# Rescheduling the early batch statistics: statistics bank of batch 2, per-batch slot offsets, and prologue order on PE, DVE and Pool

A Trainium2 kernel in raw Bass, reviewed for correctness before it was run.

## The reference

~~~python
import numpy as np
import jax
import jax.numpy as jnp
def _softmax(x, axis=-1):
    return jax.nn.softmax(x, axis=axis)
def _gelu(x):
    return jax.nn.gelu(x, approximate=True)
def _silu(x):
    return jax.nn.silu(x)
def _sigmoid(x):
    return jax.nn.sigmoid(x)
def _layernorm(x, axis=-1, eps=1e-05):
    m = jnp.mean(x, axis=axis, keepdims=True)
    v = jnp.var(x, axis=axis, keepdims=True)
    return (x - m) / jnp.sqrt(v + eps)
def _scatter_add(tgt, idx, src, axis=0):
    return tgt.at[idx].add(src)
def _segment_sum(src, seg, n):
    return jax.ops.segment_sum(src, seg, n)
kernel_name = 'mk_conv_preact_d1_conv_nhwc16_r2_6c1e6b'
def setup_inputs(seed: int=0):
    np.random.seed(seed)
    _w = jnp.asarray
    def _rec_inputs():
        import jax
        import jax.numpy as jnp
        _gk = jax.random.key(seed)
        x = -0.0002928 + 1 * jax.random.normal(jax.random.fold_in(_gk, 1), (8, 256, 32, 16), jnp.float32)
        return x
    x = _rec_inputs()
    def _L0_conv_setup():
        import jax, jax.numpy as jnp
        import numpy as np
        B, S, C_IN, M = (8, 256, 32, 16)
        C_OUT, N_HEADS = (32, 8)
        C_H = C_OUT * N_HEADS
        def _mv_linear(x, W, b):
            return jnp.einsum('oc,bscm->bsom', W, x) + b[None, None, :, None]
        key = jax.random.key(seed)
        ks = jax.random.split(key, 9)
        scale = 0.02
        return {'x': jax.random.normal(ks[0], (B, S, C_IN, M), dtype=jnp.float32), 'Wq': jax.random.normal(ks[1], (C_H, C_IN), dtype=jnp.float32) * scale, 'bq': jnp.zeros((C_H,), dtype=jnp.float32), 'Wk': jax.random.normal(ks[2], (C_H, C_IN), dtype=jnp.float32) * scale, 'bk': jnp.zeros((C_H,), dtype=jnp.float32), 'Wv': jax.random.normal(ks[3], (C_H, C_IN), dtype=jnp.float32) * scale, 'bv': jnp.zeros((C_H,), dtype=jnp.float32), 'Wo': jax.random.normal(ks[4], (C_OUT, C_H), dtype=jnp.float32) * scale, 'bo': jnp.zeros((C_OUT,), dtype=jnp.float32)}
    _L0_conv_all = _L0_conv_setup()
    _L0_conv_in = {k: v for k, v in _L0_conv_all.items() if k in ('Wq', 'bq', 'Wk', 'bk', 'Wv', 'bv', 'Wo', 'bo')}
    del _L0_conv_all
    return {'x': x, 'L0_conv_Wq': _L0_conv_in['Wq'], 'L0_conv_bq': _L0_conv_in['bq'], 'L0_conv_Wk': _L0_conv_in['Wk'], 'L0_conv_bk': _L0_conv_in['bk'], 'L0_conv_Wv': _L0_conv_in['Wv'], 'L0_conv_bv': _L0_conv_in['bv'], 'L0_conv_Wo': _L0_conv_in['Wo'], 'L0_conv_bo': _L0_conv_in['bo']}
def reference(x, L0_conv_Wq, L0_conv_bq, L0_conv_Wk, L0_conv_bk, L0_conv_Wv, L0_conv_bv, L0_conv_Wo, L0_conv_bo):
    import jax
    import jax.numpy as jnp
    def _L0_conv_ref(x, Wq, bq, Wk, bk, Wv, bv, Wo, bo):
        import jax, jax.numpy as jnp
        import numpy as np
        B, S, C_IN, M = (8, 256, 32, 16)
        C_OUT, N_HEADS = (32, 8)
        C_H = C_OUT * N_HEADS
        def _mv_linear(x, W, b):
            return jnp.einsum('oc,bscm->bsom', W, x) + b[None, None, :, None]
        Q = _mv_linear(x, Wq, bq)
        K = _mv_linear(x, Wk, bk)
        V = _mv_linear(x, Wv, bv)
        Vp = jnp.transpose(V, (0, 3, 1, 2))
        Kt = jnp.transpose(K, (0, 3, 1, 2))
        Qp = jnp.transpose(Q, (0, 3, 2, 1))
        QK = Qp @ Kt
        A = jax.nn.softmax(QK, axis=-1)
        out = jnp.einsum('bmcC,bmsC->bsCm', A, Vp)
        return _mv_linear(out, Wo, bo)
    def _gn(v, G=8, eps=1e-05):
        B_, H_, W_, C_ = v.shape
        g = v.reshape(B_, H_, W_, G, C_ // G)
        m = jnp.mean(g, axis=(1, 2, 4), keepdims=True)
        s = jnp.var(g, axis=(1, 2, 4), keepdims=True)
        return ((g - m) / jnp.sqrt(s + eps)).reshape(v.shape)
    def _ln_c(v, eps=1e-06):
        m = jnp.mean(v, axis=-1, keepdims=True)
        s = jnp.var(v, axis=-1, keepdims=True)
        return (v - m) / jnp.sqrt(s + eps)
    def _ln_t(v, eps=1e-05):
        m = jnp.mean(v, axis=-1, keepdims=True)
        s = jnp.var(v, axis=-1, keepdims=True)
        return (v - m) / jnp.sqrt(s + eps)
    def _to_tokens(v):
        B_, H_, W_, C_ = v.shape
        return v.reshape(B_, H_ * W_, C_)
    def _from_tokens(t, like):
        return t.reshape(like.shape)
    x = x + _L0_conv_ref(_gn(x), L0_conv_Wq, L0_conv_bq, L0_conv_Wk, L0_conv_bk, L0_conv_Wv, L0_conv_bv, L0_conv_Wo, L0_conv_bo)
    return x
_drawn_inputs = setup_inputs
def setup_inputs(seed=0):
    import zlib
    import numpy as np
    out = dict(_drawn_inputs(seed))
    spreads = {'L0_conv_bq': (0.0, 0.388),
     'L0_conv_bk': (0.0, 0.338),
     'L0_conv_bv': (0.0, 0.1),
     'L0_conv_bo': (0.0, 0.1)}
    factors = {'L0_conv_Wq': 8.0, 'L0_conv_Wk': 3.111}
    for name, (base, spread) in spreads.items():
        noise = np.random.default_rng([zlib.crc32(name.encode()), seed]).standard_normal(out[name].shape)
        drawn = base * np.exp(spread * noise) if base else spread * noise
        out[name] = jnp.asarray(drawn.astype(out[name].dtype))
    for name, factor in factors.items():
        out[name] = (out[name] * factor).astype(out[name].dtype)
    return out
~~~

## The kernel before

This version passed the check below.

~~~python
import numpy as np
from contextlib import ExitStack
import concourse.bass as bass
from concourse import mybir
B, S, C, M = 8, 256, 32, 16
CH = 256
G = 8
P = 128
Q = P // C
T = M // Q
SC = S // P
HC = CH // P
PER_GROUP = S * C * (M // G)
EPS = 1e-5
NP = 3
ST = NP * (C + 1)
DIAG = 0
SAME = DIAG + C
MEAN = SAME + P
PICK = MEAN + 2 * P
ONES = PICK + M
LOMASK = ONES + C
OWN = LOMASK + 1
PAIR = OWN + Q
NCONST = PAIR + 2
ANCHOR = {2: 5, 3: 20, **{j: M * (j - 2) + 3 for j in range(4, B)}}
CHAIN = dict(
    sum_rows=-19, mean=-16, gram=-11, variance=-6, t01_product=0, tb_product=3, t23_product=4,
    sum_groups=-18, read_mean=-15, read_gram=-9, sum_diagonal=-8, read_variance=-5,
    read_t0=1, read_t1=2, read_tb=4, read_t2=5, read_t3=6,
)
STATISTICS = ("sum_rows", "mean", "gram", "variance", "sum_groups", "read_mean", "read_gram", "sum_diagonal",
              "read_variance")
OUT = dict(read_acc=3, a_columns=4, read_a=6, weights=12, read_weights=14,
           y01_product=11, read_y01=12, y23_product=15)
OUT_LAST = dict(read_acc=3, a_columns=4, read_a=5, weights=8, read_weights=10,
                y01_product=1, read_y01=3, y23_product=2, read_y23=4,
                y01_second=12, read_y01_second=13, y23_second=13, read_y23_second=14)
def due(step, slot):
    for j, anchor in ANCHOR.items():
        if slot == anchor + CHAIN[step] and not (j == 2 and step in STATISTICS):
            return j
    return None
def shape_constants():
    p = np.arange(P)
    k = np.zeros((P, NCONST), np.float32)
    k[p, DIAG + p % C] = 1.0
    k[:, SAME:SAME + P] = (p[:, None] // (2 * C) == p[None, :] // (2 * C)) / PER_GROUP
    for hf in range(2):
        rows = (p // C) % 2 == hf
        k[rows, MEAN + hf * P:MEAN + (hf + 1) * P] = -1.0 / (PER_GROUP * C)
    for m in range(M):
        k[C * (m % Q) + m // Q, PICK + m] = 1.0
    k[:, ONES:ONES + C] = 1.0
    k[1:2 * C:2, LOMASK] = -1.0
    k[NP * C + 1, LOMASK] = -1.0
    k[p, OWN + p // C] = 1.0
    k[p, PAIR + p // (2 * C)] = 1.0
    return k
def build(nc, x_rows, x_cols, wq_stack, wk_rep, bk_rep, wv, wo, bv, bo_rep, consts, y_cols):
    f32 = mybir.dt.float32
    f32r = mybir.dt.float32r
    ALU = mybir.AluOpType
    ACT = mybir.ActivationFunctionType
    AX = mybir.AxisListType
    NS = 4
    NE = 2 * Q
    LEAD = 1
    AHEAD = 3
    ctx = ExitStack()
    with ctx:
        def sb(name, shape, dt=f32):
            return ctx.enter_context(nc.sbuf_tensor(name, shape, dt))
        def bank(name):
            return ctx.enter_context(nc.psum_tensor(name, [P, 512], f32))
        def sem(name):
            return ctx.enter_context(nc.semaphore(name))
        k_sb = sb("k_sb", [P, NCONST])
        wq_raw = sb("wq_raw", [ST, CH])
        wq_hi = sb("wq_hi", [ST, CH], f32r)
        wq_st = sb("wq_st", [ST, CH], f32r)
        wk_sb = sb("wk_sb", [P, CH])
        bk_sb = sb("bk_sb", [P, CH])
        wv_sb = sb("wv_sb", [P, HC, C])
        wo_sb = sb("wo_sb", [P, HC, C])
        wobv = sb("wobv", [P, HC, C])
        bv_sb = sb("bv_sb", [P, HC])
        bo_sb = sb("bo_sb", [P, 1])
        rows_all = sb("rows_all", [P, 1])
        half = sb("half", [P, T])
        xs = sb("xs", [P, B, SC, M, C])
        xT = sb("xT", [P, B, T, S])
        xc = sb("xc", [P, SC, M, C + 1])
        xcT = sb("xcT", [P, 2, T, S])
        part = sb("part", [P, G // 2])
        nm = sb("nm", [P, G])
        nm_own = sb("nm_own", [P, T, 2])
        nmT = sb("nmT", [P, B, T])
        gram = sb("gram", [P, T, C + 1])
        gdiag = sb("gdiag", [P, T, C])
        trace = sb("trace", [P, T])
        vare = sb("vare", [P, T])
        rs2 = sb("rs2", [P, T])
        rs = sb("rs", [P, B, T])
        gnorm = sb("gnorm", [P, T, C])
        ssum = sb("ssum", [P, T])
        sblk = sb("sblk", [P, 2, Q, T])
        t_sb = sb("t_sb", [P, 2, T + 1, CH])
        t_parts = sb("t_parts", [P, 2, 2, T + 1, CH], f32r)
        stack = sb("stack", [ST, 2, Q, T, CH], f32r)
        negmax = sb("negmax", [P, NS, HC])
        rowsum = sb("rowsum", [P, NE // Q, Q, HC])
        e_sb = sb("e_sb", [P, NE, HC, CH])
        recip = sb("recip", [P, T, Q, HC, C])
        a_sb = sb("a_sb", [P, CH])
        aT = sb("aT", [P, HC, M])
        ws = sb("ws", [P, HC, T, Q, C])
        wn = sb("wn", [P, T, C])
        wf = sb("wf", [P, 2, T, C])
        beff = sb("beff", [P, 2, T])
        yb = sb("yb", [P, 2, T, S])
        s_bank = [bank(f"s_bank{i}") for i in range(NS)]
        acc = bank("acc")
        bx = bank("bx")
        by = bank("by")
        bz = bank("bz")
        k_loaded = sem("k_loaded")
        w_loaded = sem("w_loaded")
        xs_loaded = [sem(f"xs_loaded{j}") for j in range(B)]
        xT_loaded = [sem(f"xT_loaded{j}") for j in range(B)]
        set_zeros = sem("set_zeros")
        set_pool = sem("set_pool")
        set_dve = sem("set_dve")
        part_mm = sem("part_mm")
        part_done = sem("part_done")
        mean_mm = sem("mean_mm")
        mean_done = sem("mean_done")
        nm_own_done = sem("nm_own_done")
        mean_cols_done = sem("mean_cols_done")
        centred = sem("centred")
        centred_by_dve = sem("centred_by_dve")
        gram_mm = sem("gram_mm")
        gram_done = sem("gram_done")
        diag_done = sem("diag_done")
        trace_done = sem("trace_done")
        var_mm = sem("var_mm")
        vare_done = sem("vare_done")
        rs_done = sem("rs_done")
        rs2_done = sem("rs2_done")
        gnorm_done = sem("gnorm_done")
        ssum_done = sem("ssum_done")
        sblk_done = sem("sblk_done")
        t01_mm = sem("t01_mm")
        t23_mm = sem("t23_mm")
        tb_mm = sem("tb_mm")
        t01_done = sem("t01_done")
        t23_done = sem("t23_done")
        tb_done = sem("tb_done")
        hi_done = sem("hi_done")
        parts_done = sem("parts_done")
        stacked = [[sem(f"stacked{side}_{q}") for q in range(Q)] for side in range(2)]
        bias_stacked = [sem(f"bias_stacked{side}") for side in range(2)]
        scores = sem("scores")
        maxed = sem("maxed")
        exped = sem("exped")
        inverted = sem("inverted")
        summed = sem("summed")
        acc_read = sem("acc_read")
        a_mm = sem("a_mm")
        a_done = sem("a_done")
        ws_done = sem("ws_done")
        xcT_done = sem("xcT_done")
        w_mm = sem("w_mm")
        wn_done = sem("wn_done")
        wf_done = sem("wf_done")
        beff_done = sem("beff_done")
        y01_mm = sem("y01_mm")
        y23_mm = sem("y23_mm")
        y01_read = sem("y01_read")
        y23_read = sem("y23_read")
        y_stored = [sem(f"y_stored{side}") for side in range(2)]
        def after(eng, s, count):
            if count > 0:
                eng.wait_ge(s, count)
        def rows_of(eng, j):
            eng.wait_ge(xs_loaded[j], 16)
            return xs[:, j]
        def stat_bank(j):
            return {1: s_bank[2], 2: s_bank[3]}.get(j, bx)
        def t23_bank(j):
            return {0: s_bank[0], 1: s_bank[1]}.get(j, bz)
        def y23_bank(j):
            return bx if j >= B - 3 else bz
        diag_m = k_sb[:, DIAG:DIAG + C]
        same_m = k_sb[:, SAME:SAME + P]
        pick_m = k_sb[:, PICK:PICK + M]
        own_m = k_sb[:, OWN:OWN + Q]
        pair_m = k_sb[:, PAIR:PAIR + 2]
        ones_m = k_sb[:, ONES:ONES + C]
        block = ctx.enter_context(nc.Block())
        @block.sync
        def _(sp):
            def load_rows(j):
                sp.dma_start(xs[:, j], x_rows[j]).then_inc(xs_loaded[j], 16)
            def load_cols(j):
                sp.dma_start(xT[:, j], x_cols[j]).then_inc(xT_loaded[j], 16)
            def stack_up(j):
                side = j % 2
                after(sp, scores, M * (j - 1))
                sp.wait_ge(hi_done, j + 1)
                def high(q):
                    part = t_parts[C * q:C * q + C, side, 0, None, 0:T, :].to_broadcast([C, 2, T, CH])
                    sp.dma_start(stack[0:2 * C, side, q, :, :].bitcast(f32), part.bitcast(f32)
                                 ).then_inc(stacked[side][q], 16)
                def low(q):
                    sp.dma_start(stack[2 * C:3 * C, side, q, :, :].bitcast(f32),
                                 t_parts[C * q:C * q + C, side, 1, 0:T, :].bitcast(f32)).then_inc(stacked[side][q], 16)
                def bias(part):
                    dst = stack[NP * C:NP * C + 2, side] if part == 0 else stack[NP * C + 2:ST, side]
                    src = t_parts[0:2 * M, side, 0, T, :] if part == 0 else t_parts[0:M, side, 1, T, :]
                    sp.dma_start(dst.bitcast(f32), src.bitcast(f32)).then_inc(bias_stacked[side], 16)
                if j == 0:
                    high(0)
                    bias(0)
                    sp.wait_ge(parts_done, 1)
                    low(0)
                    bias(1)
                    for q in range(1, Q):
                        high(q)
                        low(q)
                else:
                    for q in range(Q):
                        high(q)
                    bias(0)
                    sp.wait_ge(parts_done, j + 1)
                    bias(1)
                    for q in range(Q):
                        low(q)
            def store(j):
                sp.wait_ge(y01_read, j + 1)
                sp.wait_ge(y23_read, j + 1)
                sp.dma_start(y_cols[j], yb[:, j % 2]).then_inc(y_stored[j % 2], 16)
            for j in range(4):
                load_rows(j)
            stack_up(0)
            stack_up(1)
            load_cols(0)
            for b in range(B):
                if b >= 3:
                    store(b - 3)
                if b + 4 < B:
                    load_rows(b + 4)
                if b + 1 < B:
                    load_cols(b + 1)
                if b + 2 < B:
                    stack_up(b + 2)
            store(B - 3)
            store(B - 2)
            for h, done in enumerate((y01_read, y23_read)):
                sp.wait_ge(done, B)
                sp.dma_start(y_cols[B - 1, :, 2 * h:2 * h + 2, :], yb[:, (B - 1) % 2, 2 * h:2 * h + 2, :]
                             ).then_inc(y_stored[(B - 1) % 2], 16)
            sp.wait_ge(y_stored[B % 2], 16 * (B // 2))
            sp.wait_ge(y_stored[(B - 1) % 2], 16 * (B // 2 + 1))
        @block.tensor
        def _(pe):
            def sum_rows(j):
                src = rows_of(pe, j)
                dst = stat_bank(j)
                if j >= 3:
                    pe.wait_ge(vare_done, j)
                for ch in range(SC):
                    for hf in range(2):
                        k = 2 * ch + hf
                        mm = nc.tensor.matmul(dst[C * k:C * k + C, 0:CH], ones_m,
                                              src[:, ch, 8 * hf:8 * hf + 8, :].rearrange("p m c -> p (m c)"),
                                              start=True, stop=True)
                mm.then_inc(part_mm, 1)
            def mean(j):
                pe.wait_ge(part_done, j + 1)
                dst = stat_bank(j)
                for hf in range(2):
                    mm = nc.tensor.matmul(dst[:, 4 * hf:4 * hf + 4], k_sb[:, MEAN + P * hf:MEAN + P * hf + P],
                                          part[:, :], start=True, stop=True)
                mm.then_inc(mean_mm, 1)
            def gram_of(j):
                pe.wait_ge(mean_done, j + 1)
                pe.wait_ge(centred, j + 1)
                if j == 0:
                    pe.wait_ge(centred_by_dve, 1)
                    pe.wait_ge(set_zeros, 1)
                dst = stat_bank(j)
                for t in range(T):
                    for ch in range(SC):
                        for q in range(Q):
                            mm = nc.tensor.matmul(dst[C * q:C * q + C, (C + 1) * t:(C + 1) * (t + 1)],
                                                  xc[:, ch, Q * t + q, 0:C], xc[:, ch, Q * t + q, :],
                                                  start=(ch == 0), stop=(ch == SC - 1))
                mm.then_inc(gram_mm, 1)
            def variance(j):
                pe.wait_ge(gram_done, j + 1)
                pe.wait_ge(trace_done, j + 1)
                nc.tensor.matmul(stat_bank(j)[:, 0:T], same_m, trace[:, :], start=True, stop=True).then_inc(var_mm, 1)
            def t_product(j, first, done, dst):
                pe.wait_ge(gnorm_done, j + 1)
                if first == 0:
                    after(pe, t01_done, j)
                    after(pe, t23_done, j)
                    after(pe, y23_read, j - 4)
                elif dst is bz:
                    pe.wait_ge(t01_done, j + 1)
                for i in range(2):
                    for q in range(Q):
                        rows = slice(C * q, C * q + C)
                        mm = nc.tensor.matmul(dst[rows, CH * i:CH * i + CH], gnorm[rows, first + i, :],
                                              wk_sb[rows, :], start=True, stop=True)
                mm.then_inc(done, 1)
            def tb_product(j):
                pe.wait_ge(sblk_done, j + 1)
                after(pe, tb_done, j)
                after(pe, a_done, j - 2)
                nc.tensor.matmul(by[0:2 * M, 0:CH], sblk[:, :, :, :].rearrange("p k q t -> p (k q t)"), wk_sb[:, :],
                                 start=True, stop=True).then_inc(tb_mm, 1)
            def score(b, p):
                side = b % 2
                pe.wait_ge(stacked[side][p % Q], 32 * (b // 2 + 1))
                pe.wait_ge(bias_stacked[side], 32 * (b // 2 + 1))
                n = M * b + p
                if n == 1:
                    pe.wait_ge(t23_done, 2)
                if n in (2, 3):
                    pe.wait_ge(vare_done, n)
                after(pe, exped, n - NS + 1)
                for h in range(HC):
                    mm = nc.tensor.matmul(s_bank[p % NS][:, CH * h:CH * h + CH], wq_st[:, P * h:P * h + P],
                                          stack[:, side, p % Q, p // Q, :], start=True, stop=True)
                mm.then_inc(scores, 1)
            def column_sums(b, t, h):
                if h == 0:
                    pe.wait_ge(inverted, T * b + t + 1)
                    if t == 0:
                        after(pe, acc_read, b)
                for q in range(Q):
                    mm = nc.tensor.matmul(acc[C * q:C * q + C, 0:CH], recip[:, t, q, h, :],
                                          e_sb[:, (Q * t + q) % NE, h, :],
                                          start=(t == 0 and h == 0), stop=(t == T - 1 and h == HC - 1))
                if h == HC - 1:
                    mm.then_inc(summed, 1)
            def a_columns(j):
                pe.wait_ge(acc_read, j + 1)
                pe.wait_ge(tb_done, min(j + 3, B))
                after(pe, beff_done, j)
                for h in range(HC):
                    mm = nc.tensor.matmul(by[:, M * h:M * h + M], a_sb[:, P * h:P * h + P], pick_m,
                                          start=True, stop=True)
                mm.then_inc(a_mm, 1)
            def weights(j):
                pe.wait_ge(ws_done, j + 1)
                pe.wait_ge(a_done, j + 1)
                pe.wait_ge(tb_done, min(j + 4, B))
                for h in range(HC):
                    for q in range(Q):
                        nc.tensor.matmul(by[C * q:C * q + C, 0:T * C], wv_sb[:, h, :], ws[:, h, :, q, :],
                                         start=(h == 0), stop=(h == HC - 1))
                for h in range(HC):
                    for q in range(Q):
                        a_q = aT[:, h, :].rearrange("p (t q) -> p t q", q=Q)[:, :, q]
                        mm = nc.tensor.matmul(by[C * q:C * q + C, P:P + T], wobv[:, h, :], a_q,
                                              start=(h == 0), stop=(h == HC - 1))
                mm.then_inc(w_mm, 1)
            def y_product(j, first, done):
                pe.wait_ge(wf_done, j + 1)
                pe.wait_ge(xcT_done, j + 1)
                dst = bz if first == 0 else y23_bank(j)
                pe.wait_ge(t23_done, min(j + 5, B) if j < B - 3 else B)
                after(pe, y01_read, j)
                after(pe, y23_read, j)
                if first == 2 and dst is bz:
                    pe.wait_ge(y01_read, j + 1)
                if dst is bx:
                    pe.wait_ge(vare_done, B)
                for i in range(2):
                    for q in range(Q):
                        rows = slice(C * q, C * q + C)
                        mm = nc.tensor.matmul(dst[rows, S * i:S * i + S], wf[rows, j % 2, first + i, :],
                                              xcT[rows, j % 2, first + i, :], start=True, stop=True)
                mm.then_inc(done, 1)
            def element(b):
                last = b == B - 1
                at = OUT_LAST if last else OUT
                for p in range(M):
                    slot = M * b + p
                    if p + AHEAD < M:
                        score(b, p + AHEAD)
                    elif not last:
                        score(b + 1, p + AHEAD - M)
                    if (j := due("sum_rows", slot)) is not None:
                        sum_rows(j)
                    if slot >= Q + 1 and p % Q in (1, 2):
                        n = (slot - Q - 1) // Q
                        column_sums(n // T, n % T, p % Q - 1)
                    if b >= 1 and p == at["a_columns"]:
                        a_columns(b - 1)
                    if (j := due("mean", slot)) is not None:
                        mean(j)
                    if (j := due("t01_product", slot)) is not None:
                        t_product(j, 0, t01_mm, bz)
                    if (j := due("tb_product", slot)) is not None:
                        tb_product(j)
                    if (j := due("t23_product", slot)) is not None:
                        t_product(j, 2, t23_mm, bz)
                    if (j := due("gram", slot)) is not None:
                        gram_of(j)
                    if b >= 1 and p == at["weights"]:
                        weights(b - 1)
                    if b >= 2 and p == at["y01_product"]:
                        y_product(b - 2, 0, y01_mm)
                    if (j := due("variance", slot)) is not None:
                        variance(j)
                    if b >= 2 and p == at["y23_product"]:
                        y_product(b - 2, 2, y23_mm)
                    if last and p == at["y01_second"]:
                        y_product(b - 1, 0, y01_mm)
                    if last and p == at["y23_second"]:
                        y_product(b - 1, 2, y23_mm)
            pe.wait_ge(k_loaded, 16)
            sum_rows(0)
            mean(0)
            sum_rows(1)
            gram_of(0)
            mean(1)
            variance(0)
            sum_rows(2)
            pe.wait_ge(w_loaded, 16 * 7)
            t_product(0, 0, t01_mm, bz)
            tb_product(0)
            t_product(0, 2, t23_mm, t23_bank(0))
            gram_of(1)
            variance(1)
            mean(2)
            t_product(1, 0, t01_mm, bz)
            tb_product(1)
            t_product(1, 2, t23_mm, t23_bank(1))
            gram_of(2)
            variance(2)
            pe.wait_ge(set_dve, 2)
            for p in range(AHEAD):
                score(0, p)
            for b in range(B):
                element(b)
            for h in range(HC):
                column_sums(B - 1, T - 1, h)
            a_columns(B - 1)
            weights(B - 1)
            y_product(B - 1, 0, y01_mm)
            y_product(B - 1, 2, y23_mm)
        @block.vector
        def _(dve):
            def sum_groups(j):
                dve.wait_ge(part_mm, j + 1)
                after(dve, mean_mm, j)
                nc.vector.tensor_reduce(part[:, :], stat_bank(j)[:, 0:CH].rearrange("p (g e) -> p g e", g=G // 2),
                                        op=ALU.add, axis=AX.X).then_inc(part_done, 1)
            def read_mean(j):
                dve.wait_ge(mean_mm, j + 1)
                after(dve, centred, j)
                after(dve, nm_own_done, j)
                nc.vector.tensor_copy(nm[:, :], stat_bank(j)[:, 0:G]).then_inc(mean_done, 1)
            def read_gram(j):
                dve.wait_ge(gram_mm, j + 1)
                after(dve, sblk_done, j)
                nc.vector.tensor_copy(gram[:, :, :].rearrange("p t c -> p (t c)"),
                                      stat_bank(j)[:, 0:T * (C + 1)]).then_inc(gram_done, 1)
            def sum_diagonal(j):
                dve.wait_ge(diag_done, j + 1)
                nc.vector.tensor_reduce(trace[:, :], gdiag[:, :, :], op=ALU.add, axis=AX.X).then_inc(trace_done, 1)
            def read_variance(j):
                dve.wait_ge(var_mm, j + 1)
                after(dve, rs_done, j)
                nc.vector.tensor_scalar(vare[:, :], stat_bank(j)[:, 0:T], EPS, None, ALU.add).then_inc(vare_done, 1)
            def read_t(j, t):
                dve.wait_ge(t01_mm if t < 2 else t23_mm, j + 1)
                dve.wait_ge(ssum_done, j + 1)
                after(dve, parts_done, j - 1)
                src = bz if t < 2 else t23_bank(j)
                mm = nc.vector.scalar_tensor_tensor(t_sb[:, j % 2, t, :], bk_sb[:, :], ssum[:, t:t + 1],
                                                    src[:, CH * (t % 2):CH * (t % 2) + CH], ALU.mult, ALU.add)
                if t % 2 == 1:
                    mm.then_inc(t01_done if t < 2 else t23_done, 1)
            def read_tb(j):
                dve.wait_ge(tb_mm, j + 1)
                after(dve, parts_done, j - 1)
                nc.vector.scalar_tensor_tensor(t_sb[0:2 * M, j % 2, T, :], bk_sb[0:2 * M, :], rows_all[0:2 * M, :],
                                               by[0:2 * M, 0:CH], ALU.mult, ALU.add).then_inc(tb_done, 1)
            def maximum(b, p):
                dve.wait_ge(scores, M * b + p + 1)
                nc.vector.tensor_reduce(negmax[:, p % NS, :],
                                        s_bank[p % NS][:, :].rearrange("p (h n) -> p h n", h=HC),
                                        op=ALU.max, axis=AX.X, negate=True).then_inc(maxed, 1)
            def invert(b, t):
                dve.wait_ge(exped, M * b + Q * (t + 1))
                nc.vector.reciprocal(recip[:, t, :, :, t], rowsum[:, t % 2, :, :]).then_inc(inverted, 1)
            def read_acc(j):
                dve.wait_ge(summed, T * (j + 1))
                after(dve, a_mm, j)
                nc.vector.tensor_copy(a_sb[:, :], acc[:, 0:CH]).then_inc(acc_read, 1)
            def read_a(j):
                dve.wait_ge(a_mm, j + 1)
                after(dve, w_mm, j)
                nc.vector.tensor_copy(aT[:, :, :].rearrange("p h m -> p (h m)"),
                                      by[:, 0:HC * M]).then_inc(a_done, 1)
            def read_weights(j):
                dve.wait_ge(w_mm, j + 1)
                dve.wait_ge(rs_done, j + 1)
                after(dve, wf_done, j)
                nc.vector.tensor_tensor(wn[:, :, :], by[:, 0:T * C].rearrange("p (t c) -> p t c", t=T),
                                        rs[:, j, :, None].to_broadcast([P, T, C]), ALU.mult).then_inc(wn_done, 1)
            def read_bias(j):
                dve.wait_ge(w_mm, j + 1)
                dve.wait_ge(mean_cols_done, j + 1)
                after(dve, y01_read, j - 1)
                after(dve, y23_read, j - 1)
                nc.vector.scalar_tensor_tensor(beff[:, j % 2, :], by[:, P:P + T], bo_sb[:, :], nmT[:, j, :],
                                               ALU.add, ALU.subtract).then_inc(beff_done, 1)
            def read_y23(j):
                dve.wait_ge(y23_mm, j + 1)
                dve.wait_ge(beff_done, j + 1)
                after(dve, y_stored[j % 2], 16 * (j // 2))
                nc.vector.tensor_tensor(yb[:, j % 2, 2:4, :],
                                        y23_bank(j)[:, :].rearrange("p (i s) -> p i s", i=2),
                                        beff[:, j % 2, 2:4, None].to_broadcast([P, 2, S]), ALU.add
                                        ).then_inc(y23_read, 1)
            def element(b):
                last = b == B - 1
                at = OUT_LAST if last else OUT
                for p in range(M):
                    slot = M * b + p
                    if p + LEAD < M:
                        maximum(b, p + LEAD)
                    elif not last:
                        maximum(b + 1, p + LEAD - M)
                    if slot >= Q + 1 and p % Q == 1:
                        n = (slot - Q - 1) // Q
                        invert(n // T, n % T)
                    if b >= 3 and p == 0:
                        read_y23(b - 3)
                    if (j := due("sum_groups", slot)) is not None:
                        sum_groups(j)
                    if b >= 1 and p == at["read_acc"]:
                        read_acc(b - 1)
                    if (j := due("read_t0", slot)) is not None:
                        read_t(j, 0)
                    if (j := due("read_mean", slot)) is not None:
                        read_mean(j)
                    if (j := due("read_t1", slot)) is not None:
                        read_t(j, 1)
                    if b >= 1 and p == at["read_a"]:
                        read_a(b - 1)
                    if (j := due("read_tb", slot)) is not None:
                        read_tb(j)
                    if (j := due("read_t2", slot)) is not None:
                        read_t(j, 2)
                    if (j := due("read_t3", slot)) is not None:
                        read_t(j, 3)
                    if (j := due("read_gram", slot)) is not None:
                        read_gram(j)
                    if (j := due("sum_diagonal", slot)) is not None:
                        sum_diagonal(j)
                    if (j := due("read_variance", slot)) is not None:
                        read_variance(j)
                    if b >= 1 and p == at["read_weights"]:
                        read_weights(b - 1)
                        read_bias(b - 1)
                    if last and p == at["read_y23"]:
                        read_y23(b - 2)
                    if last and p == at["read_y23_second"]:
                        read_y23(b - 1)
            def centre_first():
                dve.wait_ge(mean_done, 1)
                shift = nm[:, :, None, None].to_broadcast([P, G, M // G, C])
                nc.vector.tensor_tensor(xc[:, 0, :, 0:C].rearrange("p (g k) c -> p g k c", g=G),
                                        xs[:, 0, 0].rearrange("p (g k) c -> p g k c", g=G), shift, ALU.add
                                        ).then_inc(centred_by_dve, 1)
            def split_wq():
                dve.wait_ge(w_loaded, 16 * 7)
                nc.vector.tensor_copy(wq_hi[:, :], wq_raw[:, :]).then_inc(set_dve, 1)
                dve.wait_ge(set_dve, 1)
                nc.vector.scalar_tensor_tensor(wq_st[:, :], wq_hi[:, :].bitcast(f32),
                                               k_sb[0:ST, LOMASK:LOMASK + 1], wq_raw[:, :], ALU.mult, ALU.add
                                               ).then_inc(set_dve, 1)
            def diagonal_first():
                dve.wait_ge(gram_mm, 1)
                nc.vector.tensor_tensor(gdiag[:, :, :], bx[:, 0:T * (C + 1)].rearrange("p (t c) -> p t c", t=T)[:, :, 0:C],
                                        diag_m[:, None, :].to_broadcast([P, T, C]), ALU.mult
                                        ).then_inc(diag_done, 1)
            def scaled_first():
                dve.wait_ge(vare_done, 1)
                nc.vector.reciprocal(rs2[:, :], vare[:, :]).then_inc(rs2_done, 1)
                dve.wait_ge(rs2_done, 1)
                nc.vector.tensor_tensor(gnorm[:, :, :], gram[:, :, 0:C], rs2[:, :, None].to_broadcast([P, T, C]),
                                        ALU.mult).then_inc(gnorm_done, 1)
            def parts_first():
                dve.wait_ge(t23_done, 1)
                dve.wait_ge(tb_done, 1)
                nc.vector.tensor_copy(t_parts[:, 0, 0].rearrange("p t n -> p (t n)"),
                                      t_sb[:, 0].rearrange("p t n -> p (t n)")).then_inc(hi_done, 1)
                dve.wait_ge(hi_done, 1)
                nc.vector.tensor_tensor(t_parts[:, 0, 1], t_sb[:, 0], t_parts[:, 0, 0].bitcast(f32), ALU.subtract
                                        ).then_inc(parts_done, 1)
            dve.wait_ge(k_loaded, 16)
            sum_groups(0)
            read_mean(0)
            centre_first()
            sum_groups(1)
            diagonal_first()
            read_gram(0)
            sum_diagonal(0)
            read_variance(0)
            scaled_first()
            read_mean(1)
            dve.wait_ge(set_pool, 1)
            read_t(0, 0)
            read_t(0, 1)
            read_tb(0)
            read_t(0, 2)
            read_t(0, 3)
            parts_first()
            split_wq()
            read_gram(1)
            sum_diagonal(1)
            read_variance(1)
            sum_groups(2)
            read_mean(2)
            read_t(1, 0)
            read_t(1, 1)
            read_tb(1)
            read_t(1, 2)
            read_t(1, 3)
            read_gram(2)
            sum_diagonal(2)
            read_variance(2)
            for p in range(LEAD):
                maximum(0, p)
            for b in range(B):
                element(b)
            def scale_wo_last(j):
                dve.wait_ge(a_done, j + 1)
                dve.wait_ge(w_mm, j)
                nc.vector.tensor_tensor(ws[:, :, :, :, :].rearrange("p h t q c -> p h (t q) c"),
                                        wo_sb[:, :, None, :].to_broadcast([P, HC, M, C]),
                                        aT[:, :, :, None].to_broadcast([P, HC, M, C]), ALU.mult
                                        ).then_inc(ws_done, 1)
            def add_identity_last(j):
                dve.wait_ge(wn_done, j + 1)
                nc.vector.tensor_tensor(wf[:, j % 2], wn[:, :, :], diag_m[:, None, :].to_broadcast([P, T, C]),
                                        ALU.add).then_inc(wf_done, 1)
            invert(B - 1, T - 1)
            read_acc(B - 1)
            read_a(B - 1)
            scale_wo_last(B - 1)
            read_weights(B - 1)
            add_identity_last(B - 1)
            read_bias(B - 1)
            read_y23(B - 1)
        @block.scalar
        def _(act):
            def exponentials(b, p):
                n = M * b + p
                act.wait_ge(maxed, n + 1)
                if p % Q == 0:
                    after(act, summed, T * b + p // Q - 1)
                for h in range(HC):
                    last = nc.scalar.activation(e_sb[:, p % NE, h, :], s_bank[p % NS][:, CH * h:CH * h + CH],
                                                ACT.Exp, bias=negmax[:, p % NS, h:h + 1],
                                                accum_out=rowsum[:, p // Q % 2, p % Q, h:h + 1])
                last.then_inc(exped, 1)
            def read_y01(j):
                act.wait_ge(y01_mm, j + 1)
                act.wait_ge(beff_done, j + 1)
                after(act, y_stored[j % 2], 16 * (j // 2))
                for i in range(2):
                    last = nc.scalar.activation(yb[:, j % 2, i, :], bz[:, S * i:S * i + S], ACT.Identity,
                                                bias=beff[:, j % 2, i:i + 1])
                last.then_inc(y01_read, 1)
            def element(b):
                last = b == B - 1
                at = OUT_LAST if last else OUT
                for p in range(M):
                    exponentials(b, p)
                    if b >= 2 and p == at["read_y01"]:
                        read_y01(b - 2)
                    if last and p == at["read_y01_second"]:
                        read_y01(b - 1)
            act.dma_start(k_sb[:, :], consts).then_inc(k_loaded, 16)
            for dst, src in ((wk_sb, wk_rep), (wq_raw, wq_stack), (bk_sb, bk_rep),
                             (bv_sb, bv), (bo_sb, bo_rep)):
                act.dma_start(dst[:, :], src).then_inc(w_loaded, 16)
            for dst, src in ((wo_sb, wo), (wv_sb, wv)):
                act.dma_start(dst[:, :, :], src.rearrange("(h p) c -> p h c", p=P)).then_inc(w_loaded, 16)
            nc.scalar.preload_act_table(ACT.Exp)
            for b in range(B):
                element(b)
            read_y01(B - 1)
        @block.gpsimd
        def _(pool):
            def centre_rows(j, chunks=range(SC)):
                pool.wait_ge(mean_done, j + 1)
                src = rows_of(pool, j)
                after(pool, gram_mm, j)
                for ch in chunks:
                    shift = nm[:, :, None, None].to_broadcast([P, G, M // G, C])
                    last = nc.gpsimd.tensor_tensor(
                        xc[:, ch, :, 0:C].rearrange("p (g k) c -> p g k c", g=G),
                        src[:, ch, :, :].rearrange("p (g k) c -> p g k c", g=G), shift, ALU.add)
                last.then_inc(centred, 1)
            def column_means(j):
                after(pool, mean_cols_done, j)
                nc.gpsimd.tensor_tensor(nm_own[:, :, :], nm[:, :].rearrange("p (t k) -> p t k", k=2),
                                        pair_m[:, None, :].to_broadcast([P, T, 2]), ALU.mult).then_inc(nm_own_done, 1)
                pool.wait_ge(nm_own_done, j + 1)
                nc.gpsimd.tensor_tensor(nmT[:, j, :], nm_own[:, :, 0], nm_own[:, :, 1], ALU.add
                                        ).then_inc(mean_cols_done, 1)
            def diagonal(j):
                pool.wait_ge(gram_done, j + 1)
                after(pool, trace_done, j)
                nc.gpsimd.tensor_tensor(gdiag[:, :, :], gram[:, :, 0:C],
                                        diag_m[:, None, :].to_broadcast([P, T, C]), ALU.mult
                                        ).then_inc(diag_done, 1)
            def power(j):
                pool.wait_ge(vare_done, j + 1)
                nc.gpsimd.tensor_tensor(rs[:, j, :], vare[:, :], half[:, :], ALU.pow).then_inc(rs_done, 1)
            def scaled_gram(j):
                pool.wait_ge(rs_done, j + 1)
                nc.gpsimd.tensor_tensor(rs2[:, :], rs[:, j, :], rs[:, j, :], ALU.mult).then_inc(rs2_done, 1)
                pool.wait_ge(rs2_done, j + 1)
                after(pool, t23_mm, j)
                nc.gpsimd.tensor_tensor(gnorm[:, :, :], gram[:, :, 0:C],
                                        rs2[:, :, None].to_broadcast([P, T, C]), ALU.mult).then_inc(gnorm_done, 1)
            def scaled_sums(j):
                pool.wait_ge(rs_done, j + 1)
                after(pool, tb_mm, j)
                after(pool, t23_done, j)
                nc.gpsimd.tensor_tensor(ssum[:, :], gram[:, :, C], rs[:, j, :], ALU.mult).then_inc(ssum_done, 1)
                pool.wait_ge(ssum_done, j + 1)
                nc.gpsimd.tensor_tensor(sblk[:, :, :, :], ssum[:, None, None, :].to_broadcast([P, 2, Q, T]),
                                        own_m[:, None, :, None].to_broadcast([P, 2, Q, T]), ALU.mult
                                        ).then_inc(sblk_done, 1)
            def high_part(j):
                pool.wait_ge(t23_done, j + 1)
                pool.wait_ge(tb_done, j + 1)
                nc.gpsimd.tensor_copy(t_parts[:, j % 2, 0].rearrange("p t n -> p (t n)"),
                                      t_sb[:, j % 2].rearrange("p t n -> p (t n)")).then_inc(hi_done, 1)
            def low_part(j):
                pool.wait_ge(hi_done, j + 1)
                nc.gpsimd.tensor_tensor(t_parts[:, j % 2, 1], t_sb[:, j % 2], t_parts[:, j % 2, 0].bitcast(f32),
                                        ALU.subtract).then_inc(parts_done, 1)
            def centre_cols(j):
                pool.wait_ge(xT_loaded[j], 16)
                pool.wait_ge(mean_cols_done, j + 1)
                after(pool, y23_mm, j - 1)
                nc.gpsimd.tensor_tensor(xcT[:, j % 2], xT[:, j], nmT[:, j, :, None].to_broadcast([P, T, S]), ALU.add
                                        ).then_inc(xcT_done, 1)
            def scale_wo(j):
                pool.wait_ge(a_done, j + 1)
                after(pool, w_mm, j)
                nc.gpsimd.tensor_tensor(ws[:, :, :, :, :].rearrange("p h t q c -> p h (t q) c"),
                                        wo_sb[:, :, None, :].to_broadcast([P, HC, M, C]),
                                        aT[:, :, :, None].to_broadcast([P, HC, M, C]), ALU.mult
                                        ).then_inc(ws_done, 1)
            def add_identity(j):
                pool.wait_ge(wn_done, j + 1)
                after(pool, y23_mm, j - 1)
                nc.gpsimd.tensor_tensor(wf[:, j % 2], wn[:, :, :], diag_m[:, None, :].to_broadcast([P, T, C]),
                                        ALU.add).then_inc(wf_done, 1)
            nc.gpsimd.memset(half[:, :], -0.5)
            nc.gpsimd.memset(rows_all[:, :], float(S))
            nc.gpsimd.memset(t_sb[:, :, T, :], 0.0)
            nc.gpsimd.memset(xc[:, :, :, C:C + 1], 1.0).then_inc(set_zeros, 1)
            nc.gpsimd.memset(recip[:, :, :, :, :], 0.0).then_inc(set_zeros, 1)
            centre_rows(0, chunks=(1,))
            column_means(0)
            centre_rows(1)
            column_means(1)
            power(0)
            scaled_sums(0)
            pool.wait_ge(w_loaded, 16 * 7)
            for h in range(HC):
                last = nc.gpsimd.tensor_scalar(wobv[:, h], wo_sb[:, h, :], bv_sb[:, h:h + 1], 0.0, ALU.mult, ALU.add)
            last.then_inc(set_pool, 1)
            diagonal(1)
            power(1)
            scaled_gram(1)
            scaled_sums(1)
            centre_rows(2)
            column_means(2)
            diagonal(2)
            high_part(1)
            low_part(1)
            power(2)
            scaled_gram(2)
            scaled_sums(2)
            def element(b):
                if b >= 1:
                    centre_cols(b - 1)
                if b + 3 < B:
                    centre_rows(b + 3)
                    column_means(b + 3)
                if b >= 1:
                    scale_wo(b - 1)
                if b + 3 < B:
                    diagonal(b + 3)
                if b + 2 < B:
                    high_part(b + 2)
                    low_part(b + 2)
                if b + 3 < B:
                    power(b + 3)
                    scaled_gram(b + 3)
                    scaled_sums(b + 3)
                if b >= 1:
                    add_identity(b - 1)
                if b == B - 1:
                    centre_cols(b)
            for b in range(B):
                element(b)
def kernel(x, L0_conv_Wq, L0_conv_bq, L0_conv_Wk, L0_conv_bk, L0_conv_Wv, L0_conv_bv, L0_conv_Wo, L0_conv_bo):
    import concourse.bacc as bacc
    from concourse.bass_utils import run_bass_kernel_spmd
    x, wq, bq, wk, bk, wv, bv, wo, bo = (np.asarray(a) for a in (
        x, L0_conv_Wq, L0_conv_bq, L0_conv_Wk, L0_conv_bk, L0_conv_Wv, L0_conv_bv, L0_conv_Wo, L0_conv_bo))
    arrays = {
        "x_rows": x.transpose(0, 1, 3, 2).reshape(B, SC, P, M, C).transpose(0, 2, 1, 3, 4),
        "x_cols": x.transpose(0, 3, 2, 1).reshape(B, T, P, S).transpose(0, 2, 1, 3),
        "wq_stack": np.concatenate([np.repeat(wq.T, 2, axis=0), wq.T, np.repeat(bq[None], NP, axis=0)]),
        "wk_rep": np.concatenate([wk.T] * Q),
        "bk_rep": np.broadcast_to(bk, (P, CH)),
        "wv": wv,
        "wo": wo.T,
        "bv": bv.reshape(HC, P).T,
        "bo_rep": np.tile(bo, Q)[:, None],
        "consts": shape_constants(),
    }
    arrays = {name: np.ascontiguousarray(a) for name, a in arrays.items()}
    nc = bacc.Bacc("TRN2", target_bir_lowering=False, num_devices=1)
    args = [nc.dram_tensor(name, a.shape, mybir.dt.from_np(a.dtype), kind="ExternalInput").ap()
            for name, a in arrays.items()]
    y = nc.dram_tensor("y_cols", (B, P, T, S), mybir.dt.float32, kind="ExternalOutput").ap()
    build(nc, *args, y)
    r = run_bass_kernel_spmd(nc, [arrays], core_ids=[0])
    return r.results[0]["y_cols"].transpose(0, 2, 1, 3).reshape(B, M, C, S).transpose(0, 3, 2, 1)
~~~

## The change

The change shortens the prologue before the first scores. Only the row sums and mean of batch 2 stay there; its gram and variance move into the first slots of the main loop through a per-batch `EARLY` table, and the anchors of batches 2 to 4 shift to make room. Batch 2 now uses `bx` for its statistics, which frees `s_bank[3]`, so the fourth score no longer has to wait for a variance. On DVE and Pool the order is rearranged so that ready work fills the waits on other engines.

~~~diff
--- before.py
+++ after.py
@@ -22,24 +22,27 @@
 LOMASK = ONES + C
 OWN = LOMASK + 1
 PAIR = OWN + Q
 NCONST = PAIR + 2
-ANCHOR = {2: 5, 3: 20, **{j: M * (j - 2) + 3 for j in range(4, B)}}
+ANCHOR = {2: 7, 3: 22, 4: 36, **{j: M * (j - 2) + 3 for j in range(5, B)}}
 CHAIN = dict(
     sum_rows=-19, mean=-16, gram=-11, variance=-6, t01_product=0, tb_product=3, t23_product=4,
     sum_groups=-18, read_mean=-15, read_gram=-9, sum_diagonal=-8, read_variance=-5,
     read_t0=1, read_t1=2, read_tb=4, read_t2=5, read_t3=6,
 )
-STATISTICS = ("sum_rows", "mean", "gram", "variance", "sum_groups", "read_mean", "read_gram", "sum_diagonal",
-              "read_variance")
+EARLY = {
+    2: {**CHAIN, **dict(gram=-7, variance=-4, read_gram=-6, sum_diagonal=-5, read_variance=-3)},
+    3: {**CHAIN, **dict(sum_rows=-17, mean=-14, gram=-10, sum_groups=-16, read_mean=-13)},
+    4: {**CHAIN, **dict(sum_rows=-18, mean=-15, sum_groups=-17, read_mean=-14)},
+}
 OUT = dict(read_acc=3, a_columns=4, read_a=6, weights=12, read_weights=14,
            y01_product=11, read_y01=12, y23_product=15)
 OUT_LAST = dict(read_acc=3, a_columns=4, read_a=5, weights=8, read_weights=10,
                 y01_product=1, read_y01=3, y23_product=2, read_y23=4,
                 y01_second=12, read_y01_second=13, y23_second=13, read_y23_second=14)
 def due(step, slot):
     for j, anchor in ANCHOR.items():
-        if slot == anchor + CHAIN[step] and not (j == 2 and step in STATISTICS):
+        if slot == anchor + EARLY.get(j, CHAIN)[step]:
             return j
     return None
 def shape_constants():
     p = np.arange(P)
@@ -185,9 +188,9 @@
         def rows_of(eng, j):
             eng.wait_ge(xs_loaded[j], 16)
             return xs[:, j]
         def stat_bank(j):
-            return {1: s_bank[2], 2: s_bank[3]}.get(j, bx)
+            return s_bank[2] if j == 1 else bx
         def t23_bank(j):
             return {0: s_bank[0], 1: s_bank[1]}.get(j, bz)
         def y23_bank(j):
             return bx if j >= B - 3 else bz
@@ -266,10 +269,10 @@
         def _(pe):
             def sum_rows(j):
                 src = rows_of(pe, j)
                 dst = stat_bank(j)
-                if j >= 3:
-                    pe.wait_ge(vare_done, j)
+                if j >= 2:
+                    pe.wait_ge(vare_done, 1 if j == 2 else j)
                 for ch in range(SC):
                     for hf in range(2):
                         k = 2 * ch + hf
                         mm = nc.tensor.matmul(dst[C * k:C * k + C, 0:CH], ones_m,
@@ -327,10 +330,10 @@
                 pe.wait_ge(bias_stacked[side], 32 * (b // 2 + 1))
                 n = M * b + p
                 if n == 1:
                     pe.wait_ge(t23_done, 2)
-                if n in (2, 3):
-                    pe.wait_ge(vare_done, n)
+                if n == 2:
+                    pe.wait_ge(vare_done, 2)
                 after(pe, exped, n - NS + 1)
                 for h in range(HC):
                     mm = nc.tensor.matmul(s_bank[p % NS][:, CH * h:CH * h + CH], wq_st[:, P * h:P * h + P],
                                           stack[:, side, p % Q, p // Q, :], start=True, stop=True)
@@ -435,15 +438,13 @@
             t_product(0, 0, t01_mm, bz)
             tb_product(0)
             t_product(0, 2, t23_mm, t23_bank(0))
             gram_of(1)
+            mean(2)
             variance(1)
-            mean(2)
             t_product(1, 0, t01_mm, bz)
             tb_product(1)
             t_product(1, 2, t23_mm, t23_bank(1))
-            gram_of(2)
-            variance(2)
             pe.wait_ge(set_dve, 2)
             for p in range(AHEAD):
                 score(0, p)
             for b in range(B):
@@ -598,13 +599,14 @@
                 nc.vector.reciprocal(rs2[:, :], vare[:, :]).then_inc(rs2_done, 1)
                 dve.wait_ge(rs2_done, 1)
                 nc.vector.tensor_tensor(gnorm[:, :, :], gram[:, :, 0:C], rs2[:, :, None].to_broadcast([P, T, C]),
                                         ALU.mult).then_inc(gnorm_done, 1)
-            def parts_first():
+            def high_part_first():
                 dve.wait_ge(t23_done, 1)
                 dve.wait_ge(tb_done, 1)
                 nc.vector.tensor_copy(t_parts[:, 0, 0].rearrange("p t n -> p (t n)"),
                                       t_sb[:, 0].rearrange("p t n -> p (t n)")).then_inc(hi_done, 1)
+            def low_part_first():
                 dve.wait_ge(hi_done, 1)
                 nc.vector.tensor_tensor(t_parts[:, 0, 1], t_sb[:, 0], t_parts[:, 0, 0].bitcast(f32), ALU.subtract
                                         ).then_inc(parts_done, 1)
             dve.wait_ge(k_loaded, 16)
@@ -614,32 +616,30 @@
             sum_groups(1)
             diagonal_first()
             read_gram(0)
             sum_diagonal(0)
+            read_mean(1)
             read_variance(0)
             scaled_first()
-            read_mean(1)
+            sum_groups(2)
+            split_wq()
             dve.wait_ge(set_pool, 1)
             read_t(0, 0)
             read_t(0, 1)
             read_tb(0)
             read_t(0, 2)
             read_t(0, 3)
-            parts_first()
-            split_wq()
+            high_part_first()
             read_gram(1)
+            low_part_first()
             sum_diagonal(1)
             read_variance(1)
-            sum_groups(2)
             read_mean(2)
             read_t(1, 0)
             read_t(1, 1)
             read_tb(1)
             read_t(1, 2)
             read_t(1, 3)
-            read_gram(2)
-            sum_diagonal(2)
-            read_variance(2)
             for p in range(LEAD):
                 maximum(0, p)
             for b in range(B):
                 element(b)
@@ -779,11 +779,11 @@
             nc.gpsimd.memset(recip[:, :, :, :, :], 0.0).then_inc(set_zeros, 1)
             centre_rows(0, chunks=(1,))
             column_means(0)
             centre_rows(1)
-            column_means(1)
             power(0)
             scaled_sums(0)
+            column_means(1)
             pool.wait_ge(w_loaded, 16 * 7)
             for h in range(HC):
                 last = nc.gpsimd.tensor_scalar(wobv[:, h], wo_sb[:, h, :], bv_sb[:, h:h + 1], 0.0, ALU.mult, ALU.add)
             last.then_inc(set_pool, 1)
@@ -792,10 +792,10 @@
             scaled_gram(1)
             scaled_sums(1)
             centre_rows(2)
             column_means(2)
+            high_part(1)
             diagonal(2)
-            high_part(1)
             low_part(1)
             power(2)
             scaled_gram(2)
             scaled_sums(2)
~~~

## The check

The check is the build for the chip, then a run in the instruction-level simulator with its race detector on. The run must end, and the outputs must be finite and agree with the reference within bounds. The ways it can end:

A. it passes
B. a data race: two accesses to the same memory (SBUF, PSUM or DRAM) that nothing orders, a PSUM bank conflict among them
C. a semaphore race: a wait that different increments can meet, or an increment or clear that is not ordered with a wait and can change what the wait sees
D. deadlock or hang: instructions wait on each other for ever, whether the build finds the cycle, the simulator stops, or the run times out
E. NaN or inf turns up in an output or on the way
F. wrong values: finite, but they differ from the reference by more than the check allows
G. a read of memory that was never written or still holds another tile's data, or an access out of bounds
H. the build refuses the kernel: no space, an operand or instruction that the hardware rules do not allow, or a check of the builder such as low-precision accumulation
I. the chip stops the program with an error

## The review, before the run

**Bank `bx`, now shared by batches 0, 2, 3 and later.** This is the riskiest part.
- `sum_rows(2)` waits `vare_done` 1. That is `read_variance(0)`, the last DVE read of batch 0; `diagonal_first`, `read_gram(0)` and `read_mean(0)` all precede it.
- The chain for batch 2 then alternates: `sum_groups(2)` on part_mm 3, `mean(2)` on part_done 3, `read_mean(2)` on mean_mm 3, `gram_of(2)` on mean_done 3. It continues with `read_gram(2)` on gram_mm 3, `variance(2)` on gram_done 3 and `read_variance(2)` on var_mm 3.
- `sum_rows(3)` waits vare_done 3. No PE write meets an unordered DVE read.

**Score banks.** `s_bank[3]` has no user before `score(0, 3)`, so dropping its wait is right. `s_bank[2]` still waits `vare_done` 2 at n == 2, and `s_bank[1]` waits `t23_done` 2. `s_bank[0]` is covered through `stacked`, `hi_done` and `t23_done`.

**Each step of each batch runs exactly once.**
- Batch 2, anchor 7: `sum_rows` -12, `mean` -9, `sum_groups` -11 and `read_mean` -8 are never due in the loop, and all four are in the prologue.
- Its `gram` falls at slot 0, `read_gram` 1, `sum_diagonal` 2, `variance` 3, `read_variance` 4, `t01_product` 7. These were removed from the prologue.
- Batch 3: `sum_rows` 5, `sum_groups` 6, `mean` 8, `read_mean` 9, `gram` 12, `read_gram` 13, `sum_diagonal` 14, `variance` 16, `read_variance` 17.
- Batch 4: 18, 19, 21, 22, 25, 27, 28, 30, 31 in the same order. Batch 5 starts at 32.
- Every step is monotone in j, so the cumulative counts keep their meaning.

**Prologue deadlock.**
- DVE `read_mean(1)` now precedes `read_variance(0)`. It needs `mean(1)`, which PE issues before `variance(0)`, plus centred 1 and nm_own_done 1, which Pool gives first.
- Pool's `centre_rows(1)` waits mean_done 2 before `power(0)` waits vare_done 1, matching the DVE order.
- `column_means(1)` moved after `scaled_sums(0)`; in the DVE prologue only `read_mean(2)` needs its count of 2.
- PE `mean(2)` before `variance(1)` needs part_done 3, signalled by DVE well before `read_gram(1)`.

**Loop deadlock.**
- `gram_of(2)` follows `score(0, 3)`. Those scores need `stack_up(0)`, hence `low_part_first`, which is in the DVE prologue.
- Pool's `high_part(1)` now precedes `diagonal(2)`. It needs t23_done 2 and tb_done 2, both signalled before DVE slot 0, so `sum_diagonal(2)` at slot 2 is reachable.
- `low_part(1)` follows `diagonal(2)`, and its result is first needed by `score(1, 0)` at PE slot 13.
- `t_product(2)` at slot 7 needs gnorm_done 3, which follows vare_done 3 from DVE slot 4.

**Reused buffers.**
- `part`: `sum_groups(2)` waits mean_mm 2.
- `nm`: `read_mean(2)` waits centred 2 and nm_own_done 2.
- `xc`: `centre_rows(2)` waits gram_mm 2.
- `gram`: `read_gram(2)` waits sblk_done 2, after Pool's other readers.
- `trace`: `read_variance(1)` has waited var_mm 2 before `sum_diagonal(2)` writes.
- `t_parts` side 0: `high_part(2)` waits t23_done 3, which follows PE's waits on every `stack_up(0)` DMA.
- `t_sb` side 0: `read_t(2, 0)` waits parts_done 1.

**Bank `by`.** `a_columns(0)` at slot 20 and `read_a(0)` at 22 come before `tb_product(3)` at 25, which waits a_done 1. `read_tb(3)` at 26 precedes `weights(0)` at 28, which waits tb_done 4. For batch 4, `tb_product` at 39 waits a_done 2 from DVE slot 38.

**Bank `bz`.** `read_t(4, 3)` at DVE slot 42 precedes `y_product(0)` at PE slot 43, which waits t23_done 5.

**Semaphores with two writers.** `hi_done`, `parts_done`, `diag_done`, `gnorm_done` and `rs2_done` take their first increment from DVE. Pool's second always follows a later DVE signal (t23_done 2, gram_done 2 or vare_done 2).

**Numerics and uninitialised reads.** No arithmetic changed. `split_wq` runs earlier but keeps its `w_loaded` and `set_dve` waits. `read_tb` still follows `set_pool`.

The least trusted place is the handover of `bx` at `1 if j == 2 else j`; it holds.

A 92%, B 3%, C 1%, D 2%, E 0.3%, F 1%, G 0.4%, H 0.2%, I 0.1%.

Forecast: A

## The result

The version passed the check.

## An earlier try

An earlier version of this change deadlocked:

~~~text
DeadlockException: Deadlock detected!
simulate(): machine quiescent with 22 timeline(s) still parked — deadlock:
  core 0 I-2189: parked on SemWait { wait: SyncWait { sync_type: semaphore, id: 129, ant_name: Some("gram_mm"), wait_mode: sem_ge_imm, wait_value: Some(3), wait_reg: None }, receive_overhead_ns: 11 }
  core 0 I-2868: parked on DeviceAcquire { device: Engine { engine: Activation, component: WAIT_STAGE }, role: OTHER, parts: DeviceParts { mask: 65535, mode: 0 } }
  core 0 I-2868: parked on SemWait { wait: SyncWait { sync_type: semaphore, id: 159, ant_name: Some("maxed"), wait_mode: sem_ge_imm, wait_value: Some(4), wait_reg: None }, receive_overhead_ns: 8 }
  core 0 I-2869: parked on DeviceAcquire { device: Engine { engine: Activation, component: WAIT_STAGE }, role: OTHER, parts: DeviceParts { mask: 65535, mode: 0 } }
  core 0 I-2871: parked on DeviceAcquire { device: Engine { engine: Activation, component: WAIT_STAGE }, role: OTHER, parts: DeviceParts { mask: 65535, mode: 0 } }
  core 0 I-2872: parked on DeviceAcquire { device: Engine { engine: Activation, component: WAIT_STAGE }, role: OTHER, parts: DeviceParts { mask: 65535, mode: 0 } }
[cut]
~~~

From that version to this one:

~~~diff
--- before.py
+++ after.py
@@ -189,7 +189,7 @@
             eng.wait_ge(xs_loaded[j], 16)
             return xs[:, j]
         def stat_bank(j):
-            return {1: s_bank[2], 2: s_bank[3]}.get(j, bx)
+            return s_bank[2] if j == 1 else bx
         def t23_bank(j):
             return {0: s_bank[0], 1: s_bank[1]}.get(j, bz)
         def y23_bank(j):
@@ -270,8 +270,8 @@
             def sum_rows(j):
                 src = rows_of(pe, j)
                 dst = stat_bank(j)
-                if j >= 3:
-                    pe.wait_ge(vare_done, j)
+                if j >= 2:
+                    pe.wait_ge(vare_done, 1 if j == 2 else j)
                 for ch in range(SC):
                     for hf in range(2):
                         k = 2 * ch + hf
@@ -331,8 +331,8 @@
                 n = M * b + p
                 if n == 1:
                     pe.wait_ge(t23_done, 2)
-                if n in (2, 3):
-                    pe.wait_ge(vare_done, n)
+                if n == 2:
+                    pe.wait_ge(vare_done, 2)
                 after(pe, exped, n - NS + 1)
                 for h in range(HC):
                     mm = nc.tensor.matmul(s_bank[p % NS][:, CH * h:CH * h + CH], wq_st[:, P * h:P * h + P],
~~~

## Which parts matter

Each of these was run through the same check:

- the change without its part at lines 331 to 440 (from `if n in (2, 3):`) of the kernel before: deadlocked ("DeadlockException: Deadlock detected! / simulate(): machine quiescent with 22 timeline(s) still parked — deadlock: /   core 0 I-2190: parked on SemWait { wait: SyncWait { sync_type: semaphore, id: 129, ant_name: Some("gram_mm"), wait_mode: sem_ge_imm, wait_value: Some(3), wait_reg: None }, receive_overhead_ns: 11 }")

## Why

**The score wait decided it.** In the kernel before, `score` held both n == 2 and n == 3 with `if n in (2, 3): pe.wait_ge(vare_done, n)`. Batch 2 kept its statistics in `s_bank[3]`, and `gram_of(2)` and `variance(2)` ran in the prologue, ahead of `score(0, 3)`.

The change moves both steps into the loop. With anchor 7 and `EARLY[2]`, `gram` is due at slot 0 and `variance` at slot 3. In PE's `element`, the score of a slot is issued before its due steps, so slot 0 runs `score(0, 3)` first and `gram_of(2)` after it.

With the old wait still in place, PE stops at `score(0, 3)` until `vare_done` reaches 3. The third increment is `read_variance(2)`, at DVE slot 4. DVE stops earlier, at slot 1, where `read_gram(2)` waits for `gram_mm` 3. That increment is `gram_of(2)`, which stands behind `score(0, 3)` on PE. PE waits for a result of its own later instruction.

The log of the earlier try fits. A waiter is parked on `gram_mm` with value 3, and an Activation waiter on `maxed` with value 4. DVE has done `maximum(0, 0)` in the prologue, `maximum(0, 1)` at slot 0 and `maximum(0, 2)` at slot 1, which makes three. PE's own parked line is not in the printed part, so its place is read from the code.

**Moving the bank alone does not help.** The run without the part at lines 331 to 440 kept `stat_bank(2)` at `bx` and deadlocked on `gram_mm` 3 too. By those line numbers the part also holds the move of `mean(2)` before `variance(1)`. That move is not the likely cause: a DVE parked at `read_gram(2)` has already passed `read_mean(2)`.

**Why dropping the wait is safe.** In this version `return s_bank[2] if j == 1 else bx` leaves `s_bank[3]` without a user before `score(0, 3)`. Dropping the wait while batch 2 stayed in `s_bank[3]` would let `gram_of(2)` overwrite the scores before `maximum(0, 3)` read them (not run).

**The new user of `bx`.** `sum_rows(2)` waits `vare_done` 1. That is `read_variance(0)`, the last read of batch 0 in that bank. `sum_rows(3)` is due at slot 5 and waits `vare_done` 3, given at DVE slot 4. Without the wait for j == 2, PE could write `bx` while DVE still read the variance of batch 0 (not run).

**The swap of `mean(2)` and `variance(1)`.** `mean(2)` waits `part_done` 3, so `sum_groups(2)` has to come early on DVE, and it now stands before `split_wq()`. Had it stayed behind `read_variance(1)`, DVE would have waited there for `var_mm` 2, from `variance(1)`. That stands behind `mean(2)`, which would wait for `sum_groups(2)`: a second cycle (not run).

**Progress in slots 0 to 4.** `variance(2)` at PE slot 3 follows `score(0, 6)`, which needs `exped` 3 and so `maxed` 3. DVE gives that at slot 1, before it waits for the gram. `variance(2)` also needs `trace_done` 3 from DVE slot 2, which needs Pool's `diagonal(2)`. That stands behind `high_part(1)`, whose waits are met in the DVE prologue.

**Not settled.** No run isolates the `vare_done` 1 wait, the DVE reordering or the Pool reordering. Whether the prologue became shorter is not shown.

## On a chip

The pass gives no time measured on a chip, and nothing shown tells whether the prologue is shorter there. The Trainium skill's page "PSUM — Partial Sum Buffer" says that two engines overlapping on one bank and quadrant raise an error and are not stalled, so each handover of `bx` between engines rests on the semaphores and the engine order in the code.

## The review in hindsight

The forecast was right. Two steps decided it: "`s_bank[3]` has no user before `score(0, 3)`, so dropping its wait is right" and "`gram_of(2)` follows `score(0, 3)`". Together they close the place where the two failing runs stopped.

One flaw is that the steps were never joined. The dropped wait was treated as harmless, not as required: with `gram_of(2)` behind `score(0, 3)` on PE, the old wait for `vare_done` 3 could not be met. The review named the `bx` handover as least trusted, while the deadlocks of the two other versions came from the score wait.

A small slip: the list that ends "`t01_product` 7. These were removed from the prologue." includes `t01_product` of batch 2, which was already a loop step, at slot 5 before the change.

## What to carry to other kernels

When a step moves later in one engine's stream, list every wait in that stream that its result feeds, even through another engine, and check that none now stands in front of the step. When the user of a shared bank moves away, look again at the wait that guarded the bank, and check what else it orders before dropping it: here, moving the batch's statistics to another bank while the old wait stayed still deadlocked. Within a loop trip, read the issue order inside the slot and across the slots: here a score is issued ahead of its slot's due steps, and `variance(2)`, three slots later, would have closed the cycle even with `gram_of(2)` ahead of `score(0, 3)` (not run).
